# Distance between score tiles and value tiles in the attention step schedule

A Trainium2 kernel in raw Bass, reviewed for correctness before it was run.

## The reference

~~~python
import numpy as np
import jax
import jax.numpy as jnp
def _softmax(x, axis=-1):
    return jax.nn.softmax(x, axis=axis)
def _gelu(x):
    return jax.nn.gelu(x, approximate=True)
def _silu(x):
    return jax.nn.silu(x)
def _sigmoid(x):
    return jax.nn.sigmoid(x)
def _layernorm(x, axis=-1, eps=1e-05):
    m = jnp.mean(x, axis=axis, keepdims=True)
    v = jnp.var(x, axis=axis, keepdims=True)
    return (x - m) / jnp.sqrt(v + eps)
def _scatter_add(tgt, idx, src, axis=0):
    return tgt.at[idx].add(src)
def _segment_sum(src, seg, n):
    return jax.ops.segment_sum(src, seg, n)
kernel_name = 'mk_seq_postln_d1_jaxref_r4_5f6fe2'
def setup_inputs(seed: int=0):
    np.random.seed(seed)
    _w = jnp.asarray
    def _L0_attn_setup():
        import jax, jax.numpy as jnp
        import numpy as np
        import math
        N_HEAD = 16
        HEAD_DIM = 64
        N_EMBD = 256
        EPS_RMS = 1e-05
        U_L2_EPS = 1e-06
        def _get_alibi_slopes(n_heads):
            def pow2(n):
                start = 2 ** (-2 ** (-(math.log2(n) - 3)))
                return [start * start ** i for i in range(n)]
            if math.log2(n_heads).is_integer():
                return pow2(n_heads)
            c = 2 ** math.floor(math.log2(n_heads))
            s = pow2(c)
            extra = _get_alibi_slopes(2 * c)
            return s + extra[0::2][:n_heads - c]
        def _rmsnorm(x, w):
            var = jnp.mean(jnp.square(x), axis=-1, keepdims=True)
            return x * jax.lax.rsqrt(var + EPS_RMS) * w
        key = jax.random.key(seed)
        ks = jax.random.split(key, 9)
        B, T = (2, 512)
        H, D, C = (N_HEAD, HEAD_DIM, N_EMBD)
        x = jax.random.normal(ks[0], (B, T, C), dtype=jnp.float32)
        sc = 1.0 / math.sqrt(C)
        Wq = jax.random.normal(ks[1], (C, H * D), dtype=jnp.float32) * sc
        Wk = jax.random.normal(ks[2], (C, H * D), dtype=jnp.float32) * sc
        Wv = jax.random.normal(ks[3], (C, H * D), dtype=jnp.float32) * sc
        Wproj = jax.random.normal(ks[4], (H * D, C), dtype=jnp.float32) * (0.5 / math.sqrt(C) / math.sqrt(12))
        q_rms_w = jnp.ones((D,), dtype=jnp.float32)
        k_rms_w = jnp.ones((D,), dtype=jnp.float32)
        omega = jnp.full((H,), math.log(math.expm1(1.0)), dtype=jnp.float32)
        u = jax.random.normal(ks[5], (H, D), dtype=jnp.float32) * (1.0 / math.sqrt(D))
        return {'x': x, 'Wq': Wq, 'Wk': Wk, 'Wv': Wv, 'Wproj': Wproj, 'q_rms_w': q_rms_w, 'k_rms_w': k_rms_w, 'omega': omega, 'u': u}
    _L0_attn_in = _L0_attn_setup()
    def _L0_ffn_setup():
        import jax, jax.numpy as jnp
        import numpy as np
        D_IN, D_HID = (256, 1024)
        def _ternary(key, shape):
            return jax.random.randint(key, shape, -1, 2).astype(jnp.float32)
        def _tlin(x, w, s):
            return jnp.einsum('bsi,oi->bso', x, w) * s
        key = jax.random.key(seed)
        ks = jax.random.split(key, 12)
        inv = lambda fan: 1.0 / np.sqrt(fan).astype(np.float32)
        return {'x': jax.random.normal(ks[0], (4, 512, D_IN), dtype=jnp.float32), 'w1_w': _ternary(ks[1], (D_HID, D_IN)), 'w1_s': jax.random.uniform(ks[2], (D_HID,), dtype=jnp.float32) * inv(D_IN), 'w2_w': _ternary(ks[3], (D_HID, D_IN)), 'w2_s': jax.random.uniform(ks[4], (D_HID,), dtype=jnp.float32) * inv(D_IN), 'h1_w': _ternary(ks[5], (D_HID, D_HID)), 'h1_s': jax.random.uniform(ks[6], (D_HID,), dtype=jnp.float32) * inv(D_HID), 'h2_w': _ternary(ks[7], (D_HID, D_HID)), 'h2_s': jax.random.uniform(ks[8], (D_HID,), dtype=jnp.float32) * inv(D_HID), 'w3_w': _ternary(ks[9], (D_IN, D_HID)), 'w3_s': jax.random.uniform(ks[10], (D_IN,), dtype=jnp.float32) * inv(D_HID)}
    _L0_ffn_in = _L0_ffn_setup()
    _d = {'L0_attn_x': _L0_attn_in['x'], 'L0_attn_Wq': _L0_attn_in['Wq'], 'L0_attn_Wk': _L0_attn_in['Wk'], 'L0_attn_Wv': _L0_attn_in['Wv'], 'L0_attn_Wproj': _L0_attn_in['Wproj'], 'L0_attn_q_rms_w': _L0_attn_in['q_rms_w'], 'L0_attn_k_rms_w': _L0_attn_in['k_rms_w'], 'L0_attn_omega': _L0_attn_in['omega'], 'L0_attn_u': _L0_attn_in['u'], 'L0_ffn_w1_w': _L0_ffn_in['w1_w'], 'L0_ffn_w1_s': _L0_ffn_in['w1_s'], 'L0_ffn_w2_w': _L0_ffn_in['w2_w'], 'L0_ffn_w2_s': _L0_ffn_in['w2_s'], 'L0_ffn_h1_w': _L0_ffn_in['h1_w'], 'L0_ffn_h1_s': _L0_ffn_in['h1_s'], 'L0_ffn_h2_w': _L0_ffn_in['h2_w'], 'L0_ffn_h2_s': _L0_ffn_in['h2_s'], 'L0_ffn_w3_w': _L0_ffn_in['w3_w'], 'L0_ffn_w3_s': _L0_ffn_in['w3_s']}
    _x0 = _d['L0_attn_x']
    _d['L0_attn_x'] = jax.random.normal(jax.random.fold_in(jax.random.key(seed), 1), (2, 2048, 256), dtype=_x0.dtype)
    del _x0
    return _d
def reference(L0_attn_x, L0_attn_Wq, L0_attn_Wk, L0_attn_Wv, L0_attn_Wproj, L0_attn_q_rms_w, L0_attn_k_rms_w, L0_attn_omega, L0_attn_u, L0_ffn_w1_w, L0_ffn_w1_s, L0_ffn_w2_w, L0_ffn_w2_s, L0_ffn_h1_w, L0_ffn_h1_s, L0_ffn_h2_w, L0_ffn_h2_s, L0_ffn_w3_w, L0_ffn_w3_s):
    def _L0_attn_ref(x, Wq, Wk, Wv, Wproj, q_rms_w, k_rms_w, omega, u):
        import jax, jax.numpy as jnp
        import numpy as np
        import math
        N_HEAD = 16
        HEAD_DIM = 64
        N_EMBD = 256
        EPS_RMS = 1e-05
        U_L2_EPS = 1e-06
        def _get_alibi_slopes(n_heads):
            def pow2(n):
                start = 2 ** (-2 ** (-(math.log2(n) - 3)))
                return [start * start ** i for i in range(n)]
            if math.log2(n_heads).is_integer():
                return pow2(n_heads)
            c = 2 ** math.floor(math.log2(n_heads))
            s = pow2(c)
            extra = _get_alibi_slopes(2 * c)
            return s + extra[0::2][:n_heads - c]
        def _rmsnorm(x, w):
            var = jnp.mean(jnp.square(x), axis=-1, keepdims=True)
            return x * jax.lax.rsqrt(var + EPS_RMS) * w
        B, T, C = x.shape
        H, D = (N_HEAD, HEAD_DIM)
        q = (x @ Wq).reshape(B, T, H, D)
        k = (x @ Wk).reshape(B, T, H, D)
        v = (x @ Wv).reshape(B, T, H, D)
        q = _rmsnorm(q, q_rms_w)
        k = _rmsnorm(k, k_rms_w)
        slopes = jnp.asarray(_get_alibi_slopes(H), dtype=jnp.float32)
        omega_eff = jax.nn.softplus(omega) * slopes
        u_n = u / jnp.maximum(jnp.linalg.norm(u, axis=-1, keepdims=True), U_L2_EPS)
        gate_logits = jnp.einsum('bthd,hd->bht', k, u_n) / math.sqrt(D)
        gate = jax.nn.softplus(gate_logits)
        idx = jnp.arange(T)
        dist = jnp.maximum(idx[:, None] - idx[None, :], 0).astype(jnp.float32)
        bias = -dist[None, None] * omega_eff[None, :, None, None] * gate[:, :, None, :]
        causal = idx[:, None] >= idx[None, :]
        bias = jnp.where(causal[None, None], bias, -jnp.inf)
        scale = 1.0 / math.sqrt(D)
        scores = jnp.einsum('bihd,bjhd->bhij', q, k) * scale + bias
        attn = jax.nn.softmax(scores, axis=-1)
        y = jnp.einsum('bhij,bjhd->bihd', attn, v).reshape(B, T, H * D)
        return y @ Wproj
    def _L0_ffn_ref(x, w1_w, w1_s, w2_w, w2_s, h1_w, h1_s, h2_w, h2_s, w3_w, w3_s):
        import jax, jax.numpy as jnp
        import numpy as np
        D_IN, D_HID = (256, 1024)
        def _ternary(key, shape):
            return jax.random.randint(key, shape, -1, 2).astype(jnp.float32)
        def _tlin(x, w, s):
            return jnp.einsum('bsi,oi->bso', x, w) * s
        h = jax.nn.silu(_tlin(x, w1_w, w1_s)) * _tlin(x, w2_w, w2_s)
        h = jax.nn.gelu(_tlin(h, h1_w, h1_s), approximate=False)
        h = jax.nn.gelu(_tlin(h, h2_w, h2_s), approximate=False)
        return _tlin(h, w3_w, w3_s)
    x = L0_attn_x
    x = _layernorm(x + _L0_attn_ref(x, L0_attn_Wq, L0_attn_Wk, L0_attn_Wv, L0_attn_Wproj, L0_attn_q_rms_w, L0_attn_k_rms_w, L0_attn_omega, L0_attn_u), axis=-1)
    x = _layernorm(x + _L0_ffn_ref(x, L0_ffn_w1_w, L0_ffn_w1_s, L0_ffn_w2_w, L0_ffn_w2_s, L0_ffn_h1_w, L0_ffn_h1_s, L0_ffn_h2_w, L0_ffn_h2_s, L0_ffn_w3_w, L0_ffn_w3_s), axis=-1)
    return x
_drawn_inputs = setup_inputs
def setup_inputs(seed=0):
    import zlib
    import numpy as np
    out = dict(_drawn_inputs(seed))
    spreads = {'L0_attn_q_rms_w': (1.0, 0.6),
     'L0_attn_k_rms_w': (1.0, 0.6),
     'L0_attn_omega': (0.5413248538970947, 0.6)}
    factors = {'L0_attn_u': 8.0,
     'L0_ffn_w1_w': 8.0,
     'L0_ffn_w1_s': 8.0,
     'L0_ffn_w2_w': 8.0,
     'L0_ffn_w2_s': 8.0,
     'L0_ffn_h1_w': 8.0,
     'L0_ffn_h1_s': 8.0,
     'L0_ffn_h2_w': 8.0,
     'L0_ffn_h2_s': 8.0,
     'L0_ffn_w3_w': 8.0,
     'L0_ffn_w3_s': 8.0}
    for name, (base, spread) in spreads.items():
        noise = np.random.default_rng([zlib.crc32(name.encode()), seed]).standard_normal(out[name].shape)
        drawn = base * np.exp(spread * noise) if base else spread * noise
        out[name] = jnp.asarray(drawn.astype(out[name].dtype))
    for name, factor in factors.items():
        out[name] = (out[name] * factor).astype(out[name].dtype)
    return out
~~~

## The kernel before

This version passed the check below.

Parts that the change does not touch are left out, as marked.

~~~python
import concourse.bass as bass
from concourse import mybir
from contextlib import ExitStack
F32 = mybir.dt.float32
F32R = mybir.dt.float32r
ACT = mybir.ActivationFunctionType
ALU = mybir.AluOpType
AX = mybir.AxisListType
B, T, C = 2, 2048, 256
H, D = 16, 64
HID = 1024
P = 128
TT = T // P
KC = C // P
QB = 512
NQB = T // QB
TQ = QB // P
NEG = -1.0e30
EPS_RMS, EPS_U, EPS_LN = 1e-5, 1e-6, 1e-5
CQ, CK, CG, CV = 0, D, 2 * D, 2 * D + 1
WCOLS = 3 * D + 2
ONE = WCOLS - 1
R_BIAS, R_SHIFT = D, 96
UNITS = [(qb, kt) for qb in range(NQB) for kt in range(TQ * (qb + 1))]
MAXES = [(qt, kc) for qt in range(TT) for kc in range(qt // TQ + 1)]
NU, NM = len(UNITS), len(MAXES)
LAG = 2
LEAD = 5
PR = 4
NPJ = TT // 2
NTR = 2 * NQB + NQB
NYM = 3
NXT = TT // 2
PAIRS = H // 2
OUTS = NQB * NYM
SOFTPLUS_PARTS = 7
GATE_PARTS = SOFTPLUS_PARTS + 2
GATE = 23
IDENT_MADE = 2
GP_CONSTANTS = 20 + H + 2
BEFORE = 2 * NU
def group_end(qb):
    return sum(1 for qt, _ in MAXES if qt // TQ <= qb)
def segment_steps(main, turned, projected, more, odd, new_x):
    extra = []
    if turned:
        extra += [(0.0, ("values in",)), (0.0, ("bias",))]
        extra += [(0.01 + 0.03 * i, ("turn", i)) for i in range(2 * NQB)]
        last_turn = 0.01 + 0.03 * (2 * NQB - 1)
        for v, (qt, kc) in enumerate(MAXES):
            qb = qt // TQ
            at = max(0.10 + 0.84 * v / (NM - 1), 0.01 + 0.03 * (2 * qb + 1) + 0.02)
            extra.append((at, ("max", v)))
            if v + 1 == group_end(qb):
                extra.append((at, ("negmax", qb)))
                extra.append((max(at + 0.04, last_turn + 0.02 + 0.001 * qb), ("shift", qb)))
    if new_x:
        extra += [(0.005 + 0.028 * j, ("new x", j)) for j in range(NXT)]
    if projected:
        extra += [(0.26 + 0.025 * j, ("project", j)) for j in range(NPJ)]
        extra += [(0.47, ("square",)), (0.56, ("sumsq",)), (0.57, ("power",)), (0.71, ("gate a", 0)), (0.72, ("gate a", 1)), (0.73, ("gate exp",)),
                  (0.74, ("gate b", 0)), (0.76, ("gate b", 1))]
        extra += [(0.78 + 0.022 * i, ("gate c", i)) for i in range(GATE_PARTS)]
    if more:
        extra += [(0.60, ("weights",))]
    if main and not odd:
        extra += [(0.12, ("output weights",))]
    extra.sort(key=lambda e: e[0])
    length = [min(TQ, TQ * (qb + 1) - kt) for qb, kt in UNITS]
    steps, done, outs = [], 0, []
    def tile(name, u):
        if u < NU if main else u >= NU:
            steps.append((name, u % NU, not main))
        elif main and turned:
            steps.append((name, u - NU, True))
    if not main:
        steps = [step for _, step in extra]
        if not turned:
            return steps
    for u in range(LEAD if main else NU, NU + LEAD):
        tile("scores", u)
        tile("values", u - LAG)
        qb, kt = UNITS[(u - LAG) % NU]
        if main and u - LAG < NU and kt == TQ * (qb + 1) - 1:
            steps.append(("divide", qb))
            if odd:
                outs += [(u + 1 + i, ("out", qb, i)) for i in range(NYM)]
        done += length[u % NU]
        while outs and outs[0][0] <= u:
            steps.append(outs.pop(0)[1])
        while main and extra and (extra[0][0] * sum(length) <= done or u == NU + LEAD - 1):
            steps.append(extra.pop(0)[1])
    assert not outs
    return steps
def attention(nc, x, wq, wk, wv, wproj, q_rms_w, k_rms_w, omega, u, sum_dram):
    ctx = ExitStack()
    with ctx:
        def sb(name, shape, dt=F32):
            return ctx.enter_context(nc.sbuf_tensor(name, shape, dt))
        def pb(name):
            return ctx.enter_context(nc.psum_tensor(name, [P, 512], F32))
        def sem(name):
            return ctx.enter_context(nc.semaphore(name))
        ident = sb("ident", [P, P])
        ident_r = sb("ident_r", [P, P], F32R)
        mask_kq = sb("mask_kq", [P, P], F32R)
        mask_qk = sb("mask_qk", [P, P], F32R)
        mask_f = sb("mask_f", [P, 2, P])
        acc = sb("acc", [P, TT, C])
        xt_hi = sb("xt_hi", [P, KC, T], F32R)
        xt_lo = sb("xt_lo", [P, KC, T], F32R)
        w_in = sb("w_in", [P, KC, WCOLS])
        w_hi = sb("w_hi", [P, KC, WCOLS], F32R)
        w_lo = sb("w_lo", [P, KC, WCOLS], F32R)
        wg_tmp = sb("wg_tmp", [P, KC, D])
        raw = sb("raw", [P, TT, WCOLS])
        values = [sb(f"values{i}", [P, TT, D + 1]) for i in range(2)]
        x_rows = [sb(f"x_rows{i}", [P, 2, C]) for i in range(2)]
        k_tok = sb("k_tok", [P, TT, P])
        q_tok = sb("q_tok", [P, TT, P])
        k_split = [sb(f"k_split{i}", [P, T], F32R) for i in range(2)]
        q_twice = [sb(f"q_twice{i}", [P, T], F32R) for i in range(2)]
        k_ext = [sb(f"k_ext{i}", [P, T], F32R) for i in range(2)]
        q_ext = [sb(f"q_ext{i}", [P, T], F32R) for i in range(2)]
        q_max = [sb(f"q_max{i}", [P, T], F32R) for i in range(2)]
        bias = [sb(f"bias{i}", [P, TT, NQB]) for i in range(2)]
        away = sb("away", [P, TT, NQB])
        key_no = sb("key_no", [P, TT])
        exps = sb("exps", [P, PR, QB])
        y_tok = sb("y_tok", [P, TT, P])
        yt_hi = sb("yt_hi", [P, QB], F32R)
        yt_lo = sb("yt_lo", [P, QB], F32R)
        wp_in = sb("wp_in", [P, C])
        wp_hi = sb("wp_hi", [P, C], F32R)
        wp_lo = sb("wp_lo", [P, C], F32R)
        sumsq = sb("sumsq", [P, 2, TT])
        mean_sq = sb("mean_sq", [P, 2, TT])
        rs = sb("rs", [P, 2, TT])
        power = sb("power", [P, 2 * TT])
        g = sb("g", [P, 10, TT])
        c_hi = sb("c_hi", [P, TT], F32R)
        jc_hi = sb("jc_hi", [P, TT], F32R)
        maxes = sb("maxes", [P, TT, NQB])
        neg_max = sb("neg_max", [P, TT], F32R)
        recip = sb("recip", [P, TQ])
        omega_eff = sb("omega_eff", [P, H])
        slopes = sb("slopes", [P, H])
        u_gate = sb("u_gate", [P, H, D])
        u_norm = sb("u_norm", [P, 2, H])
        half = sb("half", [P, H])
        one = sb("one", [P, KC])
        qk_w = sb("qk_w", [P, D])
        rms_in = sb("rms_in", [P, 2, D])
        ps_s = [pb(f"ps_s{i}") for i in range(2)]
        ps_m = [pb(f"ps_m{i}") for i in range(2)]
        ps_v = pb("ps_v")
        ps_p = pb("ps_p")
        ps_t = pb("ps_t")
        ps_y = pb("ps_y")
        s_par = sem("s_par")
        s_cg = sem("s_cg")
        s_cv = sem("s_cv")
        s_ce = sem("s_ce")
        s_pw = sem("s_pw")
        s_const = sem("s_const")
        x_in = sem("x_in")
        xr_in = [sem(f"xr_in{i}") for i in range(2)]
        w_load = sem("w_load")
        v_in = sem("v_in")
        bias_done = sem("bias_done")
        wg_t = sem("wg_t")
        wg_done = sem("wg_done")
        w_done = sem("w_done")
        wp_load = sem("wp_load")
        wp_done = sem("wp_done")
        pj_full = sem("pj_full")
        pj_free = sem("pj_free")
        sq_done = sem("sq_done")
        ss_part = sem("ss_part")
        ms_done = sem("ms_done")
        rs_done = sem("rs_done")
        nrm = sem("nrm")
        gate = sem("gate")
        gate_e = sem("gate_e")
        tok_done = sem("tok_done")
        tr_full = sem("tr_full")
        tr_free = sem("tr_free")
        qk_hi = sem("qk_hi")
        dup = [[sem(f"dup{i}{qb}") for qb in range(NQB)] for i in range(2)]
        mx_full = sem("mx_full")
        mx_free = sem("mx_free")
        nm_done = sem("nm_done")
        st_full = sem("st_full")
        ex_done = sem("ex_done")
        pv_done = sem("pv_done")
        rc_done = sem("rc_done")
        y_done = sem("y_done")
        ym_full = sem("ym_full")
        ym_free = sem("ym_free")
        yt_done = sem("yt_done")
        sum_out = sem("sum_out")
        def first_bank(j):
            return (ps_y, ps_v)[j % 2]
        class Segment:
            def __init__(self, main, turned, projected, h_projected, w, h_w, slot, pair=-1, hp=0, ym=0, yt=0, ym_last=0, new_x=False, batch=0):
                self.main, self.turned, self.projected, self.h_projected = main, turned, projected, h_projected
                self.w, self.h_w, self.slot, self.other = w, h_w, slot, 1 - slot
                self.pair, self.hp, self.ym, self.yt, self.ym_last, self.new_x = pair, hp, ym, yt, ym_last, new_x
                self.batch = batch
                self.steps = segment_steps(main is not None, turned is not None, projected is not None,
                                           w is not None, slot == 1, new_x)
            def attended(self, ahead):
                return (self.turned, self.other, self.pair + self.slot) if ahead else (self.main, self.slot, self.pair)
        def over_heads(eng, begin, segment, end):
            begin()
            segment(Segment(None, None, 0, 0, 1, 1, 1))
            segment(Segment(None, 0, 1, 1, 2, 2, 1))
            def pair_of(first, hp, batch):
                g = 2 * (first + hp)
                ym = NXT * (batch + 1) + OUTS * (first + hp)
                yt = NXT * (batch + 1) + NQB * (first + hp)
                h = 2 * hp
                segment(Segment(g, g + 1, g + 2, h + 2, g + 3, h + 3, 0, first + hp, hp, ym, yt, ym, batch=batch))
                return g, h, ym, yt
            for batch in range(B):
                first = batch * PAIRS
                with eng.Fori(0, PAIRS - 2) as hp:
# ... lines 228 to 725 left out
NTOK = 512
NBLK = B * T // NTOK
OC = HID // P
NT = NTOK // P
STAGES = 4
AR = 4
# ... lines 732 to 742 left out
def ffn_up(nc, sum_dram, x1_dram, w1_w, w1_s, w2_w, w2_s, h1_w, h1_s, a_dram):
    ctx = ExitStack()
    with ctx:
        def sb(name, shape, dt=F32):
            return ctx.enter_context(nc.sbuf_tensor(name, shape, dt))
        def pb(name):
            return ctx.enter_context(nc.psum_tensor(name, [P, 512], F32))
        def sem(name):
            return ctx.enter_context(nc.semaphore(name))
# ... lines 752 to 798 left out
        NW = 2 * len(table)
        FIRST = 8
# ... lines 801 to 996 left out
def ffn_down(nc, a_dram, x1_dram, h2_w, h2_s, w3_w, w3_s, out):
    ctx = ExitStack()
    with ctx:
        def sb(name, shape, dt=F32):
            return ctx.enter_context(nc.sbuf_tensor(name, shape, dt))
        def pb(name):
            return ctx.enter_context(nc.psum_tensor(name, [P, 512], F32))
        def sem(name):
            return ctx.enter_context(nc.semaphore(name))
# ... lines 1006 to 1048 left out
        NW = 2 * len(table)
# ... lines 1050 to 1219 left out
def program(nc, a, out):
    attended = nc.dram_tensor("attended", (B * T, C), F32, kind="Internal").ap()
    x1 = nc.dram_tensor("x1", (B * T, C), F32, kind="Internal").ap()
    hidden = nc.dram_tensor("hidden", (HID, B * T), F32, kind="Internal").ap()
# ... lines 1224 to 1228 left out
SHAPES = {"L0_attn_x": (B * T, C), "L0_attn_Wq": (C, H * D), "L0_attn_Wk": (C, H * D), "L0_attn_Wv": (C, H * D),
# ... lines 1230 to 1233 left out
def kernel(**inputs):
# ... lines 1235 to 1240 left out
    for name, shape in SHAPES.items():
        a = _np.ascontiguousarray(inputs[name]).reshape(shape)
        arrays[f"in_{name}_dram"] = a
        aps[name] = nc.dram_tensor(f"in_{name}_dram", a.shape, _mybir.dt.from_np(a.dtype), kind="ExternalInput").ap()
    out = nc.dram_tensor("out_0_dram", (B * T, C), _mybir.dt.float32, kind="ExternalOutput").ap()
# ... lines 1246 to 1249 left out
~~~

## The change

The attention schedule issues the value product of a tile a fixed number of steps after its score product, so that the exponential on another engine has time to finish. The change shortens that distance from two tiles to one, so each value product follows the next tile's score product. The five score tiles issued ahead for the next head stay as they are, and four value tiles now go ahead with them instead of three. Exponential tiles should be released sooner, with two score banks and four exponential slots unchanged.

~~~diff
--- before.py
+++ after.py
@@ -23,9 +23,9 @@
 R_BIAS, R_SHIFT = D, 96
 UNITS = [(qb, kt) for qb in range(NQB) for kt in range(TQ * (qb + 1))]
 MAXES = [(qt, kc) for qt in range(TT) for kc in range(qt // TQ + 1)]
 NU, NM = len(UNITS), len(MAXES)
-LAG = 2
+LAG = 1
 LEAD = 5
 PR = 4
 NPJ = TT // 2
 NTR = 2 * NQB + NQB
~~~

## The check

The check is the build for the chip, then a run in the instruction-level simulator with its race detector on. The run must end, and the outputs must be finite and agree with the reference within bounds. The ways it can end:

A. it passes
B. a data race: two accesses to the same memory (SBUF, PSUM or DRAM) that nothing orders, a PSUM bank conflict among them
C. a semaphore race: a wait that different increments can meet, or an increment or clear that is not ordered with a wait and can change what the wait sees
D. deadlock or hang: instructions wait on each other for ever, whether the build finds the cycle, the simulator stops, or the run times out
E. NaN or inf turns up in an output or on the way
F. wrong values: finite, but they differ from the reference by more than the check allows
G. a read of memory that was never written or still holds another tile's data, or an access out of bounds
H. the build refuses the kernel: no space, an operand or instruction that the hardware rules do not allow, or a check of the builder such as low-precision accumulation
I. the chip stops the program with an error

## The review, before the run

`LAG` shapes the step list that `segment_steps` builds, and every use shown is there. The engine bodies are left out, so their waits must be inferred from the constants and the names of semaphores and banks.

**Tile coverage.** `UNITS` has 4 + 8 + 12 + 16 = 40 entries, so `NU` is 40. A main segment runs `u` from `LEAD` = 5 to 44.
- Scores: 5..39 belong to the main head and 0..4 to the next head. This is unchanged and complete.
- Values, before: `u - LAG` ran 3..42, so main did 3..39 and the ahead part did 0..2.
- Values, after: it runs 4..43, so main does 4..39 and the ahead part does 0..3.

Each value tile is still issued once per head. The priming segment with `main` None uses `range(NU, NU + LEAD)` and issues values 0..3, which matches.

**Score banks and exponential ring.** Scores `u` go out before values `u-1`. Assuming the two `ps_s` banks alternate by tile, scores `u` need exponential `u-2` done, and values `u-1` need exponential `u-1`. With `PR = 4` slots, exponential `u` needs values `u-4`. No cycle arises here; the tensor engine only has less slack.

**Values double buffer.** `values` has two slots by head. The ahead tiles read the next head's slot, filled by "values in" at position 0.0 of the same segment. One more early tile does not change that.

**The divide steps.** This place deserves the least trust. The emission is `if main and u - LAG < NU and kt == TQ * (qb + 1) - 1: steps.append(("divide", qb))`. The last units of the four query blocks are 3, 11, 23 and 39.
- With `LAG = 2`, `u - LAG` meets 3 at `u = 5`, the first trip, then 11, 23 and 39: four divides.
- With `LAG = 1`, it starts at 4. Main meets only 11, 23 and 39.
- Unit 3 is now done by the previous segment at `u = NU + 4`, where `u - LAG` is 43. The test `u - LAG < NU` rejects it. In the priming segment `main` is false as well.

So ("divide", 0) is emitted for no head. The old lag fitted exactly: `LEAD - LAG` was 3, the index of block 0's last unit. Now it is 4, one past it.

**What depends on that divide.** A query block's sums occupy `TQ * (D + 1)` = 260 columns, which fits one bank, and `ps_v` appears to be the only accumulator for value products. The divide reads it, writes `y_tok` and presumably signals `y_done`. Before unit 4, the first of block 1, overwrites that bank, the tensor engine must wait for block 0's divide. A count by head and block would be one for the first head.

No step supplies that increment. Divide 1 comes later, and it needs `pv_done` from units 4..11, which sit behind the blocked tensor engine. The wait cannot be met, and the other engines stop behind it.

**Output counts.** In odd segments `outs` is filled only beside a divide, so ("out", 0, i) vanishes too. Each pair emits 3 × `NYM` = 9 outputs, while `OUTS = NQB * NYM` = 12 advances the `ym` base. The `ym_full`/`ym_free` counts would drift by three per pair even if the first wait were passed.

**Builder side.** `assert not outs` holds: the last divide comes at `u = 40`, and its outputs are due at 41..43, within 44. No shape, dtype or allocation changes, so a refusal could only come from a hidden lookup of the missing step.

**Races and numerics.** If block 1 did not wait for a divide, overwriting `ps_v` would race with nothing, because nothing reads block 0. The passing version's race-checked reuse of the bank makes a counted wait far more likely. An unwritten part of `y_tok` is not read, because its output steps are missing too.

Chances: A 2%, B 3%, C 3%, D 86%, E 1%, F 2%, G 1%, H 2%, I 0%.

Forecast: D

## The result

The version deadlocked.

~~~text
DeadlockException: Deadlock detected!
simulate(): machine quiescent with 23 timeline(s) still parked — deadlock:
  core 0 I-1118: parked on SemWait { wait: SyncWait { sync_type: semaphore, id: 127, ant_name: Some("tr_full"), wait_mode: sem_ge_reg, wait_value: None, wait_reg: Some("Activation_tmp_1115") }, receive_overhead_ns: 8 }
  core 0 I-1120: parked on DeviceAcquire { device: Engine { engine: Activation, component: WAIT_STAGE }, role: OTHER, parts: DeviceParts { mask: 65535, mode: 0 } }
  core 0 I-125: parked on SemWait { wait: SyncWait { sync_type: semaphore, id: 129, ant_name: Some("qk_hi"), wait_mode: sem_ge_reg, wait_value: None, wait_reg: Some("SP_tmp_122") }, receive_overhead_ns: 0 }
  core 0 I-19655: parked on SemWait { wait: SyncWait { sync_type: semaphore, id: 118, ant_name: Some("pj_free"), wait_mode: sem_ge_reg, wait_value: None, wait_reg: Some("Pool_tmp_719") }, receive_overhead_ns: 8 }
  core 0 I-19733: parked on DeviceAcquire { device: Engine { engine: PE, component: WAIT_STAGE }, role: OTHER, parts: DeviceParts { mask: 65535, mode: 0 } }
  core 0 I-4182: parked on SemWait { wait: SyncWait { sync_type: semaphore, id: 129, ant_name: Some("qk_hi"), wait_mode: sem_ge_reg, wait_value: None, wait_reg: Some("DVE_tmp_4179") }, receive_overhead_ns: 7 }
  core 0 I-4184: parked on DeviceAcquire { device: Engine { engine: DVE, component: WAIT_STAGE }, role: OTHER, parts: DeviceParts { mask: 65535, mode: 0 } }
  core 0 I-7691: parked on DeviceAcquire { device: Engine { engine: PE, component: WAIT_STAGE }, role: OTHER, parts: DeviceParts { mask: 65535, mode: 0 } }
  core 0 I-7691: parked on SemWait { wait: SyncWait { sync_type: semaphore, id: 145, ant_name: Some("y_done"), wait_mode: sem_ge_reg, wait_value: None, wait_reg: Some("PE_tmp_7688") }, receive_overhead_ns: 29 }
  core 0 I-7692: parked on DeviceAcquire { device: Engine { engine: PE, component: WAIT_STAGE }, role: OTHER, parts: DeviceParts { mask: 65535, mode: 0 } }
  core 0 I-7693: parked on DeviceAcquire { device: Engine { engine: PE, component: WAIT_STAGE }, role: OTHER, parts: DeviceParts { mask: 65535, mode: 0 } }
  core 0 I-7694: parked on DeviceAcquire { device: Engine { engine: PE, component: WAIT_STAGE }, role: OTHER, parts: DeviceParts { mask: 65535, mode: 0 } }
  Core 0: ACT waits for PE, PE waits for DVE, DVE waits for ACT.
  The program has branches, so an instruction said to be still to come may never run.
[cut]
~~~

## The repair

A later version passed the same check. Against the failing version:

~~~diff
--- before.py
+++ after.py
@@ -18,19 +18,19 @@
 NEG = -1.0e30
 EPS_RMS, EPS_U, EPS_LN = 1e-5, 1e-6, 1e-5
 CQ, CK, CG, CV = 0, D, 2 * D, 2 * D + 1
 WCOLS = 3 * D + 2
 ONE = WCOLS - 1
 R_BIAS, R_SHIFT = D, 96
 UNITS = [(qb, kt) for qb in range(NQB) for kt in range(TQ * (qb + 1))]
 MAXES = [(qt, kc) for qt in range(TT) for kc in range(qt // TQ + 1)]
 NU, NM = len(UNITS), len(MAXES)
-LAG = 1
+LAG = 2
 LEAD = 5
 PR = 4
 NPJ = TT // 2
 NTR = 2 * NQB + NQB
 NYM = 3
 NXT = TT // 2
 PAIRS = H // 2
 OUTS = NQB * NYM
 SOFTPLUS_PARTS = 7
@@ -78,19 +78,19 @@
         if not turned:
             return steps
     for u in range(LEAD if main else NU, NU + LEAD):
         tile("scores", u)
         tile("values", u - LAG)
         qb, kt = UNITS[(u - LAG) % NU]
         if main and u - LAG < NU and kt == TQ * (qb + 1) - 1:
             steps.append(("divide", qb))
             if odd:
-                outs += [(u + 1 + i, ("out", qb, i)) for i in range(NYM)]
+                outs += [(u + 1 + (i + 1) // 2, ("out", qb, i)) for i in range(NYM)]
         done += length[u % NU]
         while outs and outs[0][0] <= u:
             steps.append(outs.pop(0)[1])
         while main and extra and (extra[0][0] * sum(length) <= done or u == NU + LEAD - 1):
             steps.append(extra.pop(0)[1])
     assert not outs
     return steps
 def attention(nc, x, wq, wk, wv, wproj, q_rms_w, k_rms_w, omega, u, sum_dram):
     ctx = ExitStack()
~~~

## Which parts matter

Each of these was run through the same check:

- only the part of the repair at lines 27 to 27 (from `LAG = 1`) of the failing version: passed the check
- only the part of the repair at lines 87 to 87 (from `outs += [(u + 1 + i, ("out", qb, i)) for i in range(NYM)]`) of the failing version: deadlocked, as before

## Why

**The fault.** `LAG = 1` removes the step ("divide", 0) from the list of every head. A divide is emitted only by this test:

`if main and u - LAG < NU and kt == TQ * (qb + 1) - 1:`

Here `qb, kt` come from `UNITS[(u - LAG) % NU]`, and `u` runs from `LEAD` = 5 to 44. The last units of the four query blocks are 3, 11, 23 and 39.

- With `LAG = 2`, `u - LAG` starts at 3, so the first trip emits ("divide", 0).
- With `LAG = 1`, it starts at 4, so main meets only 11, 23 and 39.
- Unit 3 is now issued one segment earlier, at `u - LAG` = 43. There the modulo gives unit 3, but `u - LAG < NU` is false. In the priming segment `main` is false.

**How the stop comes about.** Count the start of a main segment with a head turned ahead. The trip `u = 5` appends ("scores", 5), then ("values", 4). Then `done` is 4 of `sum(length)` = 136, and ("turn", 0), placed at 0.01, follows because 1.36 <= 4. ("divide", 1) comes at `u = 12`. By the end of `u = 11`, `done` is 22, so turns 0 to 5 stand before it.

In code order on PE, ("values", 4) stands before ("turn", 0). It opens query block 1, and `ps_v` appears to be the only bank for these sums, so it would have to wait until the sums of block 0 have been divided. PE is parked on `y_done`. That this wait belongs to ("values", 4) is inferred from the list.

On ACT the parked wait is `tr_full`, which fits the turn whose PE part lies behind the blocked value tile. On DVE the parked wait is `qk_hi`, which fits the same turn and is fed by ACT. The next divide in DVE's list is behind that turn, and is the one for block 1 in any case.

The tool states the cycle: "ACT waits for PE, PE waits for DVE, DVE waits for ACT." Even if DVE could go on, block 1's divide needs value tiles that PE has not issued.

**The repair.** The line `LAG = 2` alone passed the check. It is a cure: `LEAD - LAG` is 3 again, which is the index of block 0's last unit, so all four divides are listed.

The line that respaces `outs` has nothing to do with the fault. Alone it deadlocked as before. It stands inside the divide condition and cannot restore a divide that the condition skips.

Keeping `LAG = 1` with `LEAD = 4` would also list all four divides, since `LEAD - LAG` is 3. Not run.

**Not settled.** The value of the `y_done` wait is not printed (`wait_value: None`, held in a register), nor is the loop trip on which PE stopped. The first main segment is the likely one. Whether a distance of one tile would be sound with the missing divide supplied is not run. The cause of the parked `pj_free` wait on Pool and `qk_hi` wait on SP is not traced; restoring `LAG` clears them too.

## On a chip

Yes, a chip would hang as well: PE would wait on `y_done` for an increment that the step list never issues in time, and the run would end in a timeout. This rests on the code's step list and on the Trainium skill's page "Debugging Trainium Hangs", which names an unsatisfiable set of semaphore waits as a cause of kernel hangs; no chip run is shown.

## The review in hindsight

The review was right in letter and in cause. The deciding step was to run the divide condition over `u` with both lags: "With `LAG = 1`, it starts at 4. Main meets only 11, 23 and 39." It then checked the other place where unit 3 is issued, `u - LAG` = 43, and saw that `u - LAG < NU` rejects it.

It inferred that the tensor engine waits for block 0's divide before unit 4 overwrites the bank. The tool's `y_done` wait on PE agrees.

One link is coarser than it could have been. The review says that divide 1 "needs `pv_done` from units 4..11, which sit behind the blocked tensor engine". That is a true bar, but the vector engine never came so far: it stopped on `qk_hi`. The step list pointed to this before any run, because ("turn", 0) is appended on the same trip as ("values", 4), with ("values in",) and ("bias",) between them, and well before ("divide", 1); which engines a turn uses is in the lines left out. Its phrase "the other engines stop behind it" covers the outcome without naming that path.

## What to carry to other kernels

When a constant of a software pipeline changes, list the steps at both ends of the range for the old and the new value, and count each kind of step, including those emitted as a side effect of another. Look for conditions that fire only on one exact index and for work that the change moves across a segment boundary. Here `LEAD - LAG` had to stay at or below the last index of the first block, and nothing in the code asserted it. Work that moves to the previous segment still needs its follow-up steps listed somewhere before the waits that count them, or a semaphore count can come up short.
